# A change to a kernel

A Trainium2 kernel in raw Bass. Each change is traced through the code before it is run; then its result is given, and at the end why.

## The inputs

From the reference program:

~~~python
kernel_name = 'mk_conv_preact_d4_conv_nchw64_r2_d1e8b8'
~~~

The reference program's inputs, by name, type and shape:

~~~text
x: float32 [32, 32, 32, 32]
L0_conv_Wg: float32 [32, 8]
L0_conv_bg: float32 [8]
L0_conv_Wexp: float32 [8, 32, 32, 3, 3]
L0_conv_bexp: float32 [8, 32]
L1_conv_w_route: float32 [4, 32]
L1_conv_b_route: float32 [4]
L1_conv_w_experts: float32 [4, 32, 32, 3, 3]
L2_conv_codebook: float32 [512, 32]
L3_conv_w_grid: float32 [18, 32]
L3_conv_b_grid: float32 [18]
L3_conv_w_conv: float32 [32, 32, 3, 3]
~~~

## The kernel

This version passes the check below. Parts that the changes do not touch are left out, as marked.

~~~python
from contextlib import ExitStack
import numpy as np
import concourse.bass as bass
from concourse import mybir
ALU = mybir.AluOpType
ACT = mybir.ActivationFunctionType
AX = mybir.AxisListType
# ... lines 8 to 13 stand in the diff
GROUPS = B // IMG
P = IMG * C
# ... lines 16 to 26 left out
G1 = W + 2
TAPS = 9
CODES = 512
CCH = CODES // 128
TILES = PIX // 128
CORN = 4
TROWS = 9 * 128
XP3 = TROWS + G1 + 2
ROW = TAPS * CORN * C
TC = TAPS * C
# ... lines 37 to 42 stand in the diff
def build(nc, A, out):
    ctx = ExitStack()
    with ctx:
        def sb(name, shape, dt=F32):
            return ctx.enter_context(nc.sbuf_tensor(name, shape, dt))
        def bank(name):
            return ctx.enter_context(nc.psum_tensor(name, [128, 512], F32))
        def sem(name):
            return ctx.enter_context(nc.semaphore(name))
        ident = sb("ident_sb", [128, 128])
# ... lines 53 to 59 stand in the diff
        bexp = sb("bexp_sb", [128, 2])
        wg = sb("wg_sb", [3 * C, E0])
        bg = sb("bg_sb", [PATCHES, IMG, E0])
# ... lines 63 to 72 stand in the diff
        xres = sb("xres", [128, PIX])
        xfin = sb("xfin", [128, PIX])
        xlast = sb("xlast", [128, PIX])
# ... lines 76 to 79 left out
        nr = sb("nr", [128, 4])
# ... lines 81 to 92 stand in the diff
        rt_t = sb("rt_t", [IMG * E0, PATCHES])
# ... lines 94 to 99 left out
        xp1 = sb("xp1", [128, G1 * G1])
        sm1 = sb("sm1", [128, 4, E1])
# ... lines 102 to 108 stand in the diff
        xp3 = sb("xp3", [128, XP3])
        NK = IMG * TILES * TAPS
        pos = sb("pos", [128, 2, IMG, TILES * TAPS])
# ... lines 112 to 114 left out
        idx = sb("idx_sb", [128, IMG, TILES, TAPS])
        wq = sb("wq", [128, IMG, TILES, TAPS * CORN])
        idx_slot = sb("idx_slot", [128, TILES, TAPS], U32)
# ... lines 118 to 128 stand in the diff
        loaded = sem("loaded")
        zeroed = sem("zeroed")
        sq_ready = sem("sq_ready")
        norms_ready = sem("norms_ready")
# ... lines 133 to 162 left out
        score_done = sem("score_done")
        onehot_ready = sem("onehot_ready")
# ... lines 165 to 181 stand in the diff
        conv3_done = sem("conv3_done")
        fin_ready = sem("fin_ready")
        stored = sem("stored")
# ... lines 185 to 204 stand in the diff
            for dst, src in (
                (ident[:], A["ident"]), (pick[:], A["pick_expert"]), (sume[:], A["sum_experts"]),
                (same[:], A["same_image"]), (rank[:], A["first_rank"]), (grid[:], A["grid"]),
                (w0[:], A["Wexp"]), (bexp[:], A["bexp"]), (bg[:], A["bg"].partition_broadcast(PATCHES)),
            ):
                sp.dma_start(dst, src).then_inc(loaded, 16)
            sp.wait_ge(zeroed, 1)
            for i in range(IMG):
                r = slice(C * i, C * (i + 1))
                sp.dma_start(wgrid[r, 2 * TAPS * i:2 * TAPS * (i + 1)], A["w_grid"]).then_inc(loaded, 16)
            sp.dma_start(wg[2 * C:3 * C, :], A["Wg"]).then_inc(loaded, 16)
            def load_x(g):
# ... lines 217 to 225 stand in the diff
                sp.sem_inc(sp_passed, 1)
                sp.dma_start(win_dram.rearrange("i (c n) s -> (i c) (n s)", c=C),
                             win.rearrange("p n s -> p (n s)")).then_inc(win_out, 16)
                sp.wait_ge(win_out, 16 * (g + 1))
                sp.sem_inc(sp_passed, 1)
                sp.wait_ge(tabled[IMG - 1], 16 * g)
                sp.sem_inc(sp_passed, 1)
                for i in range(IMG):
                    for dy in range(3):
                        n = CUT if dy == 2 else CUT - 1
                        sp.dma_start(xs0[C * dy:C * (dy + 1), i, :, 0:n],
                                     win_dram[i].rearrange("(p c) s -> c p s", c=C)[:, :, dy * WIN:dy * WIN + n]
                                     ).then_inc(xs0_loaded, 16)
                sp.wait_ge(yc_done, NV * (g + 1) + AHEAD)
                sp.wait_ge(y_in, 16 * g)
                for i in range(IMG):
                    sp.dma_start(y_dram[i].rearrange("(p c) s -> c p s", c=C),
                                 yc[C * i:C * (i + 1), :].rearrange("c (p s) -> c p s", s=PS * PS)
# ... lines 244 to 296 stand in the diff
                r = slice(C * i, C * (i + 1))
                act.dma_start(wmix[r], A["w_mix"]).then_inc(loaded, 16)
# ... lines 299 to 306 stand in the diff
                act.dma_start(wc[0:n, r, :], A["w_conv"][128 * r:128 * r + n, :]).then_inc(loaded, 16)
            act.wait_ge(loaded, LOADS)
# ... lines 309 to 321 stand in the diff
                    for i in range(IMG):
                        n = IMG * (NV * g + v) + i
                        for h in range(2):
                            act.wait_ge(conv0_done, 2 * n + h + 1)
                            if h == 0:
# ... lines 327 to 398 stand in the diff
                for h in range(2):
                    dve.bn_stats(stats[:, h, :], src[:, h * 512:(h + 1) * 512])
# ... lines 401 to 403 left out
                dve.tensor_scalar(ve[:], mv[:, 1:2], EPS, None, ALU.add).then_inc(var_ready, 1)
# ... lines 405 to 412 left out
                dve.drain()
# ... lines 414 to 432 stand in the diff
                dve.drain()
# ... lines 434 to 442 left out
                dve.tensor_reduce(win[:, :, WIN * WIN].rearrange("p (v h) -> p v h", h=NV),
                                  bass.AP(a.tensor, a.offset, [a.ap[0], [PS * NV, NV], [1, NV], [NV, WIN]]),
                                  AX.X, ALU.add)
# ... lines 446 to 451 stand in the diff
                dve.drain()
# ... lines 453 to 456 left out
                dve.tensor_tensor(lg[:, 1], lg[:, 0], per_image(mx[:, 0]), ALU.subtract).then_inc(diff_ready, 1)
# ... lines 458 to 469 left out
                dve.tensor_tensor(lg[:, 5], lg[:, 4], per_image(mx[:, 1]), ALU.mult).then_inc(route_ready, 1)
                dve.wait_ge(route_t, g + 1)
                dve.tensor_copy(rt_t[:], P0[0:IMG * E0, 64:64 + PATCHES]).then_inc(route_t_sb, 1)
                dve.wait_ge(route_b, g + 1)
                dve.tensor_copy(rtb[:], P1[:, 0:2 * IMG * PATCHES].rearrange("p (k n) -> p k n", n=PATCHES)
# ... lines 475 to 480 stand in the diff
                        e = ex0[:, i % 2].rearrange("p h (n s) -> p h n s", s=PS * PS)
# ... lines 482 to 495 stand in the diff
                dve.tensor_reduce(sm1[:, 0, 0:1], grid1, AX.XY, ALU.add)
                dve.drain()
                dve.tensor_scalar(sm1[:, 3, :], wroute[:], sm1[:, 0, 0:1], 1.0 / PIX, ALU.mult, ALU.mult
                                  ).then_inc(pooled, 1)
                dve.wait_ge(rlog_ready, g + 1)
                dve.tensor_tensor(sm1[:, 1, :], P0[:, 0:E1], broute[:], ALU.add).then_inc(z_ready, 1)
                dve.wait_ge(ez_ready, g + 1)
                dve.tensor_scalar(sm1[:, 2, :], sm1[:, 2, :], 1.0, None, ALU.add)
                dve.drain()
                dve.reciprocal(sm1[:, 0, :], sm1[:, 2, :])
                dve.drain()
                dve.tensor_scalar(mix[:], wmix[:, 0, :], sm1[:, 0, 0:1], None, ALU.mult)
                for e in range(1, E1):
                    dve.drain()
                    dve.scalar_tensor_tensor(out=mix[:], in0=wmix[:, e, :], scalar=sm1[:, 0, e:e + 1], in1=mix[:],
                                             op0=ALU.mult, op1=ALU.add)
                dve.drain()
# ... lines 513 to 541 stand in the diff
                dve.drain()
                dve.tensor_tensor(xfin[:], xres[:], q2[:], ALU.add).then_inc(x3_ready, 1)
                dve.drain()
                dve.wait_ge(xs3_loaded, 16 * CORN * IMG * g)
                norm(g, 3, xfin[:], xp3[:, 0:G1 * G1].rearrange("p (h w) -> p h w", w=G1)[:, 1:H + 1, 1:W + 1]
                     ).then_inc(xn3_ready, 1)
                dve.wait_ge(off_done, g + 1)
                ht = TILES // 2
                for h in range(2):
                    for a in range(2):
                        src = PP[h][:, 0:ht * IMG * 2 * TAPS].rearrange(
# ... lines 553 to 560 stand in the diff
                                      grid[:, a:a + 1, :].broadcast_to([128, IMG, TILES * TAPS]), ALU.add)
# ... lines 562 to 588 left out
                for q in range(CORN):
                    wy = (far if q // 2 else over)[:, 1]
                    wx = (far if q % 2 else over)[:, 0]
                    dve.tensor_tensor(wq[:].rearrange("p i t (k q) -> p (i t k) q", q=CORN)[:, :, q], wx, wy, ALU.mult)
                dve.drain()
# ... lines 594 to 646 stand in the diff
                    m = pe.matmul(P0[0:PATCHES, E0 * i:E0 * (i + 1)], xs0[2 * C:3 * C, i, :, CUT - 1],
# ... lines 648 to 650 left out
                pe.sem_inc(pe_passed, 1)
                pe.transpose(P0[0:IMG * E0, 64:64 + PATCHES], lg[:, 5].rearrange("p i e -> p (i e)"),
                             ident[0:PATCHES, 0:PATCHES]).then_inc(route_t, 1)
                pe.wait_ge(route_t_sb, g + 1)
                pe.wait_ge(cells_sb, 3 * IMG * g)
# ... lines 656 to 659 left out
                pe.sem_inc(pe_passed, 1)
                def conv(v, i):
                    n = IMG * (NV * g + v) + i
                    pe.wait_ge(relu_done, 2 * (n - 1) + AHEAD)
# ... lines 664 to 670 left out
                def add_up(v, i):
                    n = IMG * (NV * g + v) + i
                    pe.wait_ge(gated, n + 1)
                    if i == 0:
                        pe.wait_ge(yc_done, NV * g + v + AHEAD)
# ... lines 676 to 679 left out
                with pe.Fori(0, NV) as v:
                    for i in range(IMG):
# ... lines 682 to 689 stand in the diff
                grid1 = xp1[:].rearrange("p (h w) -> p h w", w=G1)
                for h in range(2):
                    for k in range(TAPS):
# ... lines 693 to 747 stand in the diff
                    n = IMG * 2 * TAPS
# ... lines 749 to 778 stand in the diff
    pick = np.zeros((IMG * E0, 2 * IMG, 128), f)
# ... lines 780 to 791 left out
    return {
# ... lines 793 to 796 left out
        "code_iota": np.tile(np.arange(CODES, dtype=f), (128, 1)),
# ... lines 798 to 828 left out
~~~

## The check

Each version is built for the chip and then run in the instruction-level simulator with its race detector on. The run must end, and the outputs must be finite and agree with the reference within bounds. A version can fail by a data race, a semaphore race, a deadlock, NaN or inf, wrong values, a read of memory that it has not written, or a refusal by the build. The simulator fills memory that was never written with NaN and refuses most reads of bytes that still belong to an earlier tile.

## Change 1, to the kernel above

~~~diff
--- before.py
+++ after.py
@@ -8,6 +8,8 @@
 F32 = mybir.dt.float32
 I32 = mybir.dt.int32
 U32 = mybir.dt.uint32
+BF16 = mybir.dt.bfloat16
+F16 = mybir.dt.float16
 B, C, H, W = 32, 32, 32, 32
 PIX = H * W
 IMG = 4
@@ -37,6 +39,7 @@
 EPS = 1e-5
 AHEAD = 3
 STORED_AHEAD = 16 * (IMG + 1)
+PARTS = 3
 INPUTS = ["x", "Wg", "bg", "Wexp", "bexp", "w_route", "b_route", "w_mix", "codebook", "codebook_t",
           "w_grid", "b_grid", "w_conv", "ident", "pick_expert", "sum_experts", "same_image",
           "code_iota", "first_rank", "grid"]
@@ -53,7 +56,7 @@
         pick = sb("pick_sb", [IMG * E0, 2 * IMG, 128])
         sume = sb("sume_sb", [128, C])
         same = sb("same_sb", [128, 128])
-        iota = sb("iota_sb", [128, CODES])
+        iota = sb("iota_sb", [128, CODES], F16)
         rank = sb("rank_sb", [PATCHES, IMG, E0])
         grid = sb("grid_sb", [128, 2, TILES * TAPS])
         w0 = sb("w0", [3 * C, 3, 2, 128])
@@ -63,10 +66,10 @@
         wmix = sb("wmix", [128, E1, TC])
         wroute = sb("wroute", [128, E1])
         broute = sb("broute", [128, E1])
-        cb2 = sb("cb2", [C + 1, CODES])
-        cbsq = sb("cbsq", [C, CODES])
+        cb2 = sb("cb2", [128, CODES])
         negone = sb("negone", [C, 1])
-        codes = sb("codes", [128, CCH, C])
+        codes = sb("codes", [128, CCH * C])
+        codes_b = sb("codes_b", [128, PARTS, CCH * C], BF16)
         wgrid = sb("wgrid", [128, IMG * 2 * TAPS])
         bgrid = sb("bgrid", [128, 2 * TAPS])
         wc = sb("wc", [128, 3, C])
@@ -81,12 +84,12 @@
         xp0 = sb("xp0", [128, G0 * G0])
         arena = sb("arena", [128, IMG * PATCHES * CUT])
         xs0 = arena[0:3 * C, :].rearrange("p (i n s) -> p i n s", i=IMG, s=CUT)
-        onehot = arena[:, 0:2 * CODES].rearrange("p (b n) -> p b n", b=2)
-        onehot_t = arena[:, 2 * CODES:4 * CODES].rearrange("p (b n) -> p b n", b=2)
-        o3 = 4 * CODES
-        xs3 = arena[:, o3:o3 + 2 * TROWS].rearrange("p (b n) -> p b n", b=2)
-        o3 += 2 * TROWS
-        cells = arena[:, o3:o3 + TROWS]
+        xs3 = arena[:, 0:2 * TROWS].rearrange("p (b n) -> p b n", b=2)
+        cells = arena[:, 2 * TROWS:3 * TROWS]
+        cbsq = arena[0:C, 0:CODES]
+        iota_f = arena[:, CODES:2 * CODES]
+        qx = arena[:, 0:PIX].rearrange("p (t c) -> p t c", c=128)
+        codes_rest = arena[:, 2 * CODES:2 * CODES + CCH * C]
         rowsum = sb("rowsum", [128, G0, NV])
         lg = sb("lg", [PATCHES, 6, IMG, E0])
         mx = sb("mx", [PATCHES, 3, IMG])
@@ -102,7 +105,10 @@
         mix = sb("mix", [128, TC])
         bd1 = sb("bd1", [128, TAPS, 128])
         xn2 = sb("xn2", [128, PIX])
-        xs2 = sb("xs2", [C + 1, 2, 128])
+        xs2 = sb("xs2", [128, IMG, 128])
+        onehot = sb("onehot", [128, 2, CODES], BF16)
+        onehot_t = sb("onehot_t", [128, 2, CODES], BF16)
+        ident_b = sb("ident_b", [128, 128], BF16)
         top = sb("top", [128, 2, 8])
         code = sb("code", [128, 2, 8], U32)
         q2 = sb("q2", [128, PIX])
@@ -118,11 +124,12 @@
         w_slot = sb("w_slot", [128, TILES, TAPS * CORN])
         ring = sb("ring", [128, TILES, ROW])
         pair = sb("pair", [128, TAPS, 2, C])
-        samp = sb("samp", [128, 2, TC])
-        samp_t = sb("samp_t", [128, 3, 256])
+        samp = sb("samp", [128, TC])
+        samp_t = sb("samp_t", [128, 3, 128])
         fin = sb("fin", [128, PIX])
-        P0, P1, P2, P3, P4, PT, PT2, PO = [bank(f"bank{n}") for n in range(8)]
-        PP = [P0, P1, P2, P3]
+        P0, P1, P2, P3, P4, P5, PT, PO = [bank(f"bank{n}") for n in range(8)]
+        PP = [P0, P1, P2, P3, P4]
+        SCORES = [P0, P1, P3, P5]
         win_dram = nc.dram_tensor("windows", [IMG, C * PATCHES, WROW], F32).ap()
         y_dram = nc.dram_tensor("y_patches", [IMG, C * PATCHES, PS * PS], F32).ap()
         table = [nc.dram_tensor(f"cells_{i}", [TROWS, CORN * C], F32).ap() for i in range(IMG)]
@@ -165,17 +172,18 @@
         turned = sem("turned")
         turned_sb = sem("turned_sb")
         q_done = sem("q_done")
-        q_sb = sem("q_sb")
+        qx_ready = sem("qx_ready")
+        qx_turned = sem("qx_turned")
         xn3_ready = sem("xn3_ready")
         flat3_ready = sem("flat3_ready")
         off_done = sem("off_done")
-        off_read = sem("off_read")
         xs3_loaded = sem("xs3_loaded")
         cells_t = sem("cells_t")
         cells_sb = sem("cells_sb")
         tabled = [sem(f"tabled{i}") for i in range(IMG)]
         granted = sem("granted")
-        gathered = [sem(f"gathered{t}") for t in range(TILES)]
+        gathered = [sem("gathered_even"), sem("gathered_odd")]
+        tile_ready = sem("tile_ready")
         samp_ready = sem("samp_ready")
         samp_turned = sem("samp_turned")
         samp_sb = sem("samp_sb")
@@ -185,20 +193,15 @@
         pe_passed, dve_passed = sem("pe_passed"), sem("dve_passed")
         pool_passed, sp_passed = sem("pool_passed"), sem("sp_passed")
         block = ctx.enter_context(nc.Block())
-        def schedule(eng, front, late, back):
-            for part in front:
-                part(0)
-            late(0)
+        def schedule(eng, front, tile, end):
+            front(0, lambda i, t: None, lambda i: None)
             with eng.Fori(0, GROUPS - 1) as g:
-                for i in range(IMG):
-                    back(g, i, stage=True)
-                    if i < IMG - 1:
-                        front[i](g + 1)
-                late(g + 1)
+                front(g + 1, lambda i, t: tile(g, i, t), lambda i: end(g, i))
             for i in range(IMG):
-                back(GROUPS - 1, i, stage=i < IMG - 1)
-        def view0(t, i, v):
-            pass
+                tile(GROUPS - 1, i, 0)
+                with eng.Fori(1, TILES) as t:
+                    tile(GROUPS - 1, i, t)
+                end(GROUPS - 1, i)
         @block.sync
         def _(sp):
             sp.sem_inc(stored, STORED_AHEAD)
@@ -217,9 +220,8 @@
                 sp.wait_ge(x3_ready, g)
                 sp.dma_start(xres[:], A["x"].rearrange("(g p) n -> g p n", p=P)[bass.ds(g, 1)]
                              .rearrange("g p n -> (g p) n")).then_inc(x_loaded, 16)
-            def front0(g):
-                if isinstance(g, int):
-                    load_x(g)
+            def front(g, tile, end):
+                load_x(g)
                 sp.wait_ge(win_ready, g + 1)
                 sp.sem_inc(sp_passed, 1)
                 sp.wait_ge(xs0_loaded, 16 * 3 * IMG * g)
@@ -244,53 +246,63 @@
                                  ).then_inc(y_out, 16)
                 sp.wait_ge(y_out, 16 * IMG * (g + 1))
                 sp.dma_start(yb[:], y_dram.rearrange("i (c n) s -> (i c) (n s)", c=C)).then_inc(y_in, 16)
-            def front1(g):
+                end(0)
+                end(1)
+                def shift(i):
+                    if i >= 2:
+                        sp.wait_ge(cells_t, IMG * g + i - 1)
+                    for q in range(CORN):
+                        f = (q // 2) * G1 + q % 2
+                        sp.dma_start(xs3[C * q:C * (q + 1), i % 2, :],
+                                     xp3[C * i:C * (i + 1), f:f + TROWS]).then_inc(xs3_loaded, 16)
+                def write_table(i):
+                    sp.wait_ge(cells_sb, 3 * (IMG * g + i + 1))
+                    sp.sem_inc(sp_passed, 1)
+                    if not isinstance(g, int):
+                        sp.wait_ge(samp_ready, TILES * (IMG * (g - 1) + i + 1))
+                        sp.sem_inc(sp_passed, 1)
+                    sp.dma_start(table[i].rearrange("(n p) c -> p n c", p=128),
+                                 cells.rearrange("p (n c) -> p n c", c=128)).then_inc(tabled[i], 16)
+                sp.wait_ge(xn3_ready, g + 1)
+                shift(0)
+                shift(1)
+                for i in range(IMG):
+                    write_table(i)
+                    if i + 2 < IMG:
+                        shift(i + 2)
+                    if i == 0:
+                        end(2)
+                end(3)
+            def tile(g, i, t):
                 pass
-            def write_table(g, i):
-                sp.wait_ge(xn3_ready, g + 1)
-                if i >= 2:
-                    sp.wait_ge(cells_t, IMG * g + i - 1)
-                for q in range(CORN):
-                    f = (q // 2) * G1 + q % 2
-                    sp.dma_start(xs3[C * q:C * (q + 1), i % 2, :],
-                                 xp3[C * i:C * (i + 1), f:f + TROWS]).then_inc(xs3_loaded, 16)
-                sp.wait_ge(cells_sb, 3 * (IMG * g + i + 1))
-                sp.sem_inc(sp_passed, 1)
-                if isinstance(g, int):
-                    assert g == 0
-                else:
-                    sp.wait_ge(samp_ready, TILES * (IMG * (g - 1) + i + 1))
-                    sp.sem_inc(sp_passed, 1)
-                sp.dma_start(table[i].rearrange("(n p) c -> p n c", p=128),
-                             cells.rearrange("p (n c) -> p n c", c=128)).then_inc(tabled[i], 16)
-            def front2(g):
-                for i in range(IMG - 1):
-                    write_table(g, i)
-            def late(g):
-                write_table(g, IMG - 1)
-            def back(g, i, stage):
-                if i == 0 and not isinstance(g, int):
-                    load_x(g + 1)
-                sp.wait_ge(fin_ready, TILES // 2 * (IMG * g + i + 1) + AHEAD)
+            def end(g, i):
+                sp.wait_ge(fin_ready, TILES * (IMG * g + i + 1))
                 sp.wait_ge(stored, 16 * (IMG * g + i) + STORED_AHEAD)
                 rows = A["out"].rearrange("(n p) m -> n p m", p=C)
                 sp.dma_start(rows[bass.ds(IMG * g + i, 1)].rearrange("n p m -> (n p) m"),
                              fin[C * i:C * (i + 1), :]).then_inc(stored, 16)
-            schedule(sp, [front0, front1, front2], late, back)
+            schedule(sp, front, tile, end)
             sp.wait_ge(stored, 16 * B + STORED_AHEAD)
         @block.gpsimd
         def _(pool):
+            def seen(n):
+                pool.wait_ge(gathered[n % 2], 16 * TAPS * (TILES * IMG // 2 * g + n // 2 + 1))
+                pool.sem_inc(tile_ready, 1)
             with pool.Fori(0, GROUPS) as g:
                 for i in range(IMG):
                     pool.wait_ge(tabled[i], 16 * (g + 1))
                     for t in range(TILES):
-                        pool.wait_ge(granted, IMG * TILES * g + TILES * i + t + 1)
+                        n = TILES * i + t
+                        pool.wait_ge(granted, IMG * TILES * g + n + 1)
                         pool.sem_inc(pool_passed, 1)
                         for k in range(TAPS):
                             pool.indirect_dma_start(
                                 ring[:, t, CORN * C * k:CORN * C * (k + 1)], None, table[i],
                                 bass.IndirectOffsetOnAxis(ap=idx_slot[:, t, k:k + 1], axis=0),
-                            ).then_inc(gathered[t], 16)
+                            ).then_inc(gathered[t % 2], 16)
+                        if n > 0:
+                            seen(n - 1)
+                seen(IMG * TILES - 1)
         @block.scalar
         def _(act):
             for i in range(IMG):
@@ -299,8 +311,9 @@
                 act.dma_start(wroute[r], A["w_route"]).then_inc(loaded, 16)
             act.dma_start(broute[:], A["b_route"].partition_broadcast(128)).then_inc(loaded, 16)
             act.dma_start(cb2[0:C, :], A["codebook_t"]).then_inc(loaded, 16)
-            act.dma_start(codes[:], A["codebook"].rearrange("(k p) c -> p k c", p=128)).then_inc(loaded, 16)
-            act.dma_start(iota[:], A["code_iota"]).then_inc(loaded, 16)
+            act.dma_start(codes[:].rearrange("p (k c) -> p k c", c=C),
+                          A["codebook"].rearrange("(k p) c -> p k c", p=128)).then_inc(loaded, 16)
+            act.dma_start(iota_f, A["code_iota"]).then_inc(loaded, 16)
             act.dma_start(bgrid[:], A["b_grid"].partition_broadcast(128)).then_inc(loaded, 16)
             for r in range(3):
                 n = min(128, TC - 128 * r)
@@ -309,13 +322,14 @@
             act.sem_inc(relu_done, AHEAD)
             act.sem_inc(turned_sb, AHEAD)
             act.sem_inc(yc_done, AHEAD)
-            act.sem_inc(q_sb, AHEAD)
-            act.sem_inc(samp_sb, AHEAD)
             def root(g, n):
                 act.wait_ge(var_ready, 4 * g + n + 1)
                 act.activation(sd[:], ve[:], ACT.Sqrt).then_inc(sd_ready, 1)
-            def front0(g):
+            def front(g, tile, end):
+                tile(0, 0)
                 root(g, 0)
+                tile(0, 1)
+                tile(0, 2)
                 act.wait_ge(diff_ready, g + 1)
                 act.activation(lg[:, 2], lg[:, 1], ACT.Exp).then_inc(exp_ready, 1)
                 def row(v):
@@ -327,72 +341,83 @@
                                 act.wait_ge(sum0_done, n - 1 + AHEAD)
                             act.activation(ex0[:, i % 2, h, :], PP[2 * (i % 2) + h][:, 0:ROWN], ACT.Relu,
                                            bias=bexp[:, h:h + 1]).then_inc(relu_done, 1)
+                        if i == 1:
+                            tile(0, v + 3)
                     act.wait_ge(sum0_done, IMG * (NV * g + v + 1) + AHEAD)
                     act.wait_ge(win_out, 16 * (g + 1))
                     act.copy(yc[:, bass.ds(v * ROWN, ROWN)], P4[:, 0:ROWN]).then_inc(yc_done, 1)
                 with act.Fori(0, NV) as v:
                     row(v)
-            def front1(g):
+                for t in range(TILES // 2):
+                    tile(1, t)
                 root(g, 1)
                 act.wait_ge(z_ready, g + 1)
                 act.activation(sm1[:, 2, :], sm1[:, 1, :], ACT.Exp, scale=-1.0).then_inc(ez_ready, 1)
+                for t in range(TILES // 2, TILES):
+                    tile(1, t)
                 root(g, 2)
                 act.wait_ge(xn2_ready, g + 1)
                 def stage(t, i):
                     n = IMG * (TILES * g + t) + i
-                    act.wait_ge(score_done, n - 1 + AHEAD)
-                    act.copy(xs2[0:C, i % 2, :], xn2[C * i:C * (i + 1), bass.ds(128 * t, 128)]
+                    act.wait_ge(score_done, n - 3 + AHEAD)
+                    act.copy(xs2[0:C, i, :], xn2[C * i:C * (i + 1), bass.ds(128 * t, 128)]
                              ).then_inc(staged2, 1)
                 def turn(t, i):
                     n = IMG * (TILES * g + t) + i
                     act.wait_ge(turned, n + 1 + AHEAD)
                     act.wait_ge(q_done, n - 1 + AHEAD)
-                    act.copy(onehot_t[:, i % 2, :], PP[2 + i % 2][:, :]).then_inc(turned_sb, 1)
-                def out_q(t):
+                    act.copy(onehot_t[:, i % 2, :], P2[:, :]).then_inc(turned_sb, 1)
+                def codes_out(t):
                     act.wait_ge(q_done, IMG * (TILES * g + t + 1) + AHEAD)
-                    act.copy(q2[:, bass.ds(128 * t, 128)], P4[:, 0:128]).then_inc(q_sb, 1)
-                stage(0, 0)
-                stage(0, 1)
-                def body(t, last):
+                    act.copy(qx[:, bass.ds(t, 1), :].rearrange("p a c -> p (a c)"), P4[:, 0:128]).then_inc(qx_ready, 1)
+                def body(t, first, last):
                     for i in range(IMG):
-                        if i + 2 < IMG:
-                            stage(t, i + 2)
+                        if i == 0:
+                            stage(t, IMG - 1)
                         elif not last:
-                            stage(t + 1, i + 2 - IMG)
+                            stage(t + 1, i - 1)
                         turn(t, i)
-                    out_q(t)
-                with act.Fori(0, TILES - 1) as t:
-                    body(t, False)
-                body(TILES - 1, True)
-            def cells_copy(g, i):
-                n = IMG * g + i
-                for b in range(3):
-                    act.wait_ge(cells_t, n + 1)
-                    if b == 0:
-                        if i > 0:
-                            act.wait_ge(tabled[i - 1], 16 * (g + 1))
-                        else:
-                            act.wait_ge(tabled[IMG - 1], 16 * g)
-                    m = 512 if b < 2 else 128
-                    act.copy(cells[:, 512 * b:512 * b + m], PP[1 + b][:, 0:m]).then_inc(cells_sb, 1)
-            def front2(g):
+                        if i == 1:
+                            tile(2, t)
+                            if not first:
+                                codes_out(t - 1)
+                for i in range(IMG - 1):
+                    stage(0, i)
+                body(0, True, False)
+                with act.Fori(1, TILES - 1) as t:
+                    body(t, False, False)
+                body(TILES - 1, False, True)
+                codes_out(TILES - 1)
                 root(g, 3)
                 act.wait_ge(xn3_ready, g + 1)
                 act.copy(xn2[:].rearrange("p (h w) -> p h w", w=W),
                          xp3[:, 0:G1 * G1].rearrange("p (h w) -> p h w", w=G1)[:, 1:H + 1, 1:W + 1]
                          ).then_inc(flat3_ready, 1)
-                for i in range(IMG - 1):
-                    cells_copy(g, i)
-            def late(g):
-                cells_copy(g, IMG - 1)
-            def back(g, i, stage):
-                with act.Fori(0, TILES // 2) as p:
-                    n = TILES // 2 * (IMG * g + i) + p
-                    act.wait_ge(samp_turned, 2 * n + 2 + AHEAD)
-                    act.wait_ge(conv3_done, n + AHEAD)
-                    act.copy(samp_t[:, 0:2, :], PT[:, :].rearrange("p (r n) -> p r n", r=2)).then_inc(samp_sb, 1)
-                    act.copy(samp_t[0:C, 2, :], PT2[0:C, 0:256]).then_inc(samp_sb, 1)
-            schedule(act, [front0, front1, front2], late, back)
+                def cells_copy(i):
+                    for b in range(3):
+                        act.wait_ge(cells_t, IMG * g + i + 1)
+                        if b == 0:
+                            if i > 0:
+                                act.wait_ge(tabled[i - 1], 16 * (g + 1))
+                            else:
+                                act.wait_ge(tabled[IMG - 1], 16 * g)
+                        m = 512 if b < 2 else 128
+                        act.copy(cells[:, 512 * b:512 * b + m], PP[2 + b][:, 0:m]).then_inc(cells_sb, 1)
+                cells_copy(0)
+                cells_copy(1)
+                for t in range(TILES):
+                    tile(3, t)
+                    if t in (2, 5):
+                        cells_copy(2 if t == 2 else 3)
+            def tile(g, i, t):
+                n = TILES * (IMG * g + i) + t
+                act.wait_ge(samp_turned, n + 1)
+                act.wait_ge(conv3_done, n)
+                act.copy(samp_t[:, 0:2, :], PT[:, 0:256].rearrange("p (r n) -> p r n", r=2)).then_inc(samp_sb, 1)
+                act.copy(samp_t[0:C, 2, :], PT[0:C, 256:384]).then_inc(samp_sb, 1)
+            def end(g, i):
+                pass
+            schedule(act, front, tile, end)
         @block.vector
         def _(dve):
             def norm(g, n, src, dst):
@@ -414,19 +439,28 @@
                 return dve.tensor_scalar(dst, src if len(dst.shape) == 2 else src.rearrange("p (h w) -> p h w", w=W),
                                          mv[:, 0:1], nr[:, 3:4], ALU.subtract, ALU.mult)
             dve.sem_inc(onehot_ready, AHEAD)
-            dve.sem_inc(fin_ready, AHEAD)
-            for t in (wgrid, xp0, xp1, xp3, bd1):
-                dve.memset(t[:], 0.0)
+            for t in (wgrid[:], xp0[:], xp1[:], xp3[:], bd1[:], xs2[:], cb2[C:2 * C, :], cb2[2 * C:, :]):
+                dve.memset(t, 0.0)
+            dve.drain()
             dve.memset(xs2[C:C + 1, :, :], 1.0)
             dve.memset(negone[:], -1.0)
             dve.drain()
             dve.sem_inc(zeroed, 1)
             dve.wait_ge(loaded, LOADS)
-            dve.tensor_tensor(cbsq[:], cb2[0:C, :], cb2[0:C, :], ALU.mult).then_inc(sq_ready, 1)
+            dve.tensor_copy(iota[:], iota_f)
+            dve.tensor_copy(ident_b[:], ident[:])
+            for k in range(PARTS):
+                dve.tensor_copy(codes_b[:, k, :], codes[:] if k == 0 else codes_rest)
+                dve.drain()
+                if k < PARTS - 1:
+                    dve.tensor_tensor(codes_rest, codes[:] if k == 0 else codes_rest, codes_b[:, k, :], ALU.subtract)
+                    dve.drain()
+            dve.tensor_tensor(cbsq, cb2[0:C, :], cb2[0:C, :], ALU.mult).then_inc(sq_ready, 1)
             dve.wait_ge(norms_ready, 1)
             dve.tensor_copy(cb2[C:C + 1, :], P0[C:C + 1, :])
             dve.tensor_scalar(cb2[0:C, :], cb2[0:C, :], 2.0, None, ALU.mult)
-            def front0(g):
+            def front(g, tile, end):
+                tile(0, 0)
                 dve.wait_ge(x_loaded, 16 * (g + 1))
                 grid0 = xp0[:].rearrange("p (h w) -> p h w", w=G0)
                 norm(g, 0, xres[:], grid0[:, 1:H + 1, 1:W + 1])
@@ -446,6 +480,8 @@
                 dve.drain()
                 dve.tensor_scalar(win[:, :, WIN * WIN], win[:, :, WIN * WIN], 1.0 / (WIN * WIN), None, ALU.mult
                                   ).then_inc(win_ready, 1)
+                tile(0, 1)
+                tile(0, 2)
                 dve.wait_ge(logit_ready, g + 1)
                 dve.tensor_tensor(lg[:, 0], P0[0:PATCHES, 0:IMG * E0].rearrange("p (i e) -> p i e", i=IMG),
                                   bg[:], ALU.add)
@@ -475,6 +511,7 @@
                                 ).then_inc(route_ready, 1)
                 dve.drain()
                 with dve.Fori(0, NV) as v:
+                    tile(0, v + 3)
                     for i in range(IMG):
                         n = IMG * (NV * g + v) + i
                         dve.wait_ge(relu_done, 2 * (n + 1) + AHEAD)
@@ -482,14 +519,15 @@
                         r = rtb[:, 2 * i:2 * i + 2, bass.ds(NV * v, NV)].unsqueeze(3)
                         dve.tensor_tensor(e, e, r.broadcast_to([128, 2, NV, PS * PS]), ALU.mult
                                           ).then_inc(gated, 1)
+                end(0)
+                for t in range(TILES // 2):
+                    tile(1, t)
                 dve.wait_ge(y_in, 16 * (g + 1))
                 for v in range(H // PS):
                     x = xres[:, PS * W * v:PS * W * (v + 1)].rearrange("p (r h q) -> p r h q", r=PS, q=PS)
                     y = yb[:, ROWN * v:ROWN * v + PS * PS * (W // PS)].rearrange("p (h r q) -> p r h q", r=PS, q=PS)
                     dve.tensor_tensor(x, x, y, ALU.add)
                 dve.drain()
-            def front1(g):
-                dve.wait_ge(off_done, g)
                 grid1 = xp1[:].rearrange("p (h w) -> p h w", w=G1)[:, 1:H + 1, 1:W + 1]
                 norm(g, 1, xres[:], grid1)
                 dve.drain()
@@ -513,29 +551,39 @@
                 for i in range(IMG):
                     r = slice(C * i, C * (i + 1))
                     dve.tensor_copy(bd1[r, :, r], mix[r, :].rearrange("p (k o) -> p k o", o=C)).then_inc(bd_ready, 1)
+                for t in range(TILES // 2, TILES):
+                    tile(1, t)
                 for h in range(2):
                     dve.wait_ge(conv1_done, 2 * g + h + 1)
                     x = xres[:, 512 * h:512 * (h + 1)]
                     dve.tensor_tensor(x, x, PP[1 + h][:, :], ALU.add).then_inc(x2_ready, 1)
-                dve.drain()
+                end(1)
+                dve.drain()
+                dve.wait_ge(off_done, g)
                 norm(g, 2, xres[:], xn2[:]).then_inc(xn2_ready, 1)
                 def unit(t, i):
                     n = IMG * (TILES * g + t) + i
                     dve.wait_ge(score_done, n + 1 + AHEAD)
                     dve.sem_inc(dve_passed, 1)
-                    dve.max(top[:, i % 2, :], PP[i % 2][:, :])
+                    dve.max(top[:, i % 2, :], SCORES[i][:, :])
                     dve.drain()
-                    dve.max_index(code[:, i % 2, :], top[:, i % 2, :], PP[i % 2][:, :])
+                    dve.max_index(code[:, i % 2, :], top[:, i % 2, :], SCORES[i][:, :])
                     dve.drain()
                     dve.wait_ge(turned, n - 1 + AHEAD)
                     dve.tensor_scalar(onehot[:, i % 2, :], iota[:], code[:, i % 2, 0:1], None, ALU.is_equal
                                       ).then_inc(onehot_ready, 1)
-                with dve.Fori(0, TILES) as t:
+                def units(t):
+                    tile(2, t)
                     for i in range(IMG):
                         unit(t, i)
-            def front2(g):
-                dve.wait_ge(q_sb, TILES * (g + 1) + AHEAD)
-                dve.tensor_tensor(q2[:], q2[:], xn2[:], ALU.subtract)
+                units(0)
+                with dve.Fori(1, TILES) as t:
+                    units(t)
+                end(2)
+                for h in range(2):
+                    c = slice(512 * h, 512 * (h + 1))
+                    dve.wait_ge(qx_turned, 2 * g + h + 1)
+                    dve.tensor_tensor(q2[:, c], PP[h][:, :], xn2[:, c], ALU.subtract)
                 dve.tensor_copy(xlast[P - C:P, :], xfin[P - C:P, :]) if not isinstance(g, int) else None
                 dve.drain()
                 dve.tensor_tensor(q2[:], q2[:], xn2[:], ALU.add)
@@ -553,8 +601,7 @@
                             "p (t i k a) -> p a i t k", t=ht, i=IMG, a=2)[:, a]
                         dst = pos[:, a].rearrange("p i (t k) -> p i t k", k=TAPS)[:, :, ht * h:ht * (h + 1), :]
                         b = bgrid[:].rearrange("p (k a) -> p a k", a=2)[:, a].unsqueeze(1).unsqueeze(1)
-                        dve.tensor_tensor(dst, src, b.broadcast_to([128, IMG, ht, TAPS]), ALU.add
-                                          ).then_inc(off_read, 1)
+                        dve.tensor_tensor(dst, src, b.broadcast_to([128, IMG, ht, TAPS]), ALU.add)
                 dve.drain()
                 for a in range(2):
                     dve.tensor_tensor(pos[:, a], pos[:, a],
@@ -594,53 +641,53 @@
                 if isinstance(g, int):
                     for t in range(TILES):
                         stage_slot(0, t)
+                for t in range(TILES):
+                    tile(3, t)
+                end(3)
             def stage_slot(i, t):
-                dve.tensor_copy(w_slot[:, t, :], wq[:, i, t, :])
-                dve.tensor_scalar(idx_slot[:, t, :], idx[:, i, t, :], float(G1 + 1), None, ALU.add
-                                  ).then_inc(granted, 1)
-            def late(g):
-                pass
-            def back(g, i, stage):
-                def residual(p):
-                    n = TILES // 2 * (IMG * g + i) + p
-                    dve.wait_ge(conv3_done, n + 1 + AHEAD)
-                    if p == 0:
-                        dve.wait_ge(stored, 16 * (IMG * (g - 1) + i + 1) + STORED_AHEAD)
-                    src = xlast if i == IMG - 1 and not (isinstance(g, int)) else xfin
-                    r = slice(C * i, C * (i + 1))
-                    c = slice(256 * p, 256 * (p + 1))
-                    dve.tensor_tensor(fin[r, c], src[r, c], PO[r, 0:256], ALU.add).then_inc(fin_ready, 1)
-                for t in range(TILES):
-                    n = TILES * (IMG * g + i) + t
-                    dve.wait_ge(gathered[t], 16 * TAPS * (IMG * g + i + 1))
-                    s = ring[:, t, :].rearrange("p (n c) -> p n c", c=C)
-                    w = w_slot[:, t, :].unsqueeze(2).broadcast_to([128, TAPS * CORN, C])
-                    dve.tensor_tensor(s, s, w, ALU.mult)
-                    dve.drain()
-                    s = ring[:, t, :].rearrange("p (k y n) -> p k y n", k=TAPS, y=2)
-                    dve.tensor_tensor(pair[:].rearrange("p k x c -> p k (x c)"), s[:, :, 0], s[:, :, 1], ALU.add)
-                    dve.drain()
-                    if stage:
-                        stage_slot((i + 1) % IMG, t)
-                    dve.wait_ge(samp_turned, n - 1 + AHEAD)
-                    dve.tensor_tensor(samp[:, t % 2, :].rearrange("p (k c) -> p k c", c=C), pair[:, :, 0], pair[:, :, 1],
-                                      ALU.add).then_inc(samp_ready, 1)
-                    dve.drain()
-                    if t % 2 and t > 1:
-                        residual(t // 2 - 1)
-                residual(TILES // 2 - 1)
-            schedule(dve, [front0, front1, front2], late, back)
+                dve.tensor_copy(w_slot[:, bass.ds(t, 1), :], wq[:, i, bass.ds(t, 1), :])
+                dve.tensor_scalar(idx_slot[:, bass.ds(t, 1), :], idx[:, i, bass.ds(t, 1), :], float(G1 + 1), None,
+                                  ALU.add).then_inc(granted, 1)
+            def residual(g, i, t):
+                dve.wait_ge(conv3_done, TILES * (IMG * g + i) + t + 1)
+                src = xlast if i == IMG - 1 and not isinstance(g, int) else xfin
+                r = slice(C * i, C * (i + 1))
+                dve.tensor_tensor(fin[r, bass.ds(128 * t, 128)], src[r, bass.ds(128 * t, 128)], PO[r, 0:128],
+                                  ALU.add).then_inc(fin_ready, 1)
+            def tile(g, i, t):
+                first = isinstance(t, int) and t == 0
+                n = TILES * (IMG * g + i) + t
+                dve.wait_ge(tile_ready, n + 1)
+                s = ring[:, bass.ds(t, 1), :].rearrange("p a (n c) -> p (a n) c", c=C)
+                w = w_slot[:, bass.ds(t, 1), :].rearrange("p a n -> p (a n)").unsqueeze(2)
+                dve.tensor_tensor(s, s, w.broadcast_to([128, TAPS * CORN, C]), ALU.mult)
+                dve.drain()
+                s = ring[:, bass.ds(t, 1), :].rearrange("p a (k y n) -> p (a k) y n", k=TAPS, y=2)
+                dve.tensor_tensor(pair[:].rearrange("p k x c -> p k (x c)"), s[:, :, 0], s[:, :, 1], ALU.add)
+                dve.drain()
+                if not (isinstance(g, int) and i == IMG - 1):
+                    stage_slot((i + 1) % IMG, t)
+                dve.wait_ge(samp_turned, n)
+                dve.tensor_tensor(samp[:].rearrange("p (k c) -> p k c", c=C), pair[:, :, 0], pair[:, :, 1],
+                                  ALU.add).then_inc(samp_ready, 1)
+                if first:
+                    dve.wait_ge(stored, 16 * (IMG * (g - 1) + i + 1) + STORED_AHEAD)
+                else:
+                    residual(g, i, t - 1)
+            def end(g, i):
+                residual(g, i, TILES - 1)
+            schedule(dve, front, tile, end)
         @block.tensor
         def _(pe):
             pe.sem_inc(sum0_done, AHEAD)
             pe.sem_inc(score_done, AHEAD)
             pe.sem_inc(q_done, AHEAD)
             pe.sem_inc(turned, AHEAD)
-            pe.sem_inc(samp_turned, AHEAD)
-            pe.sem_inc(conv3_done, AHEAD)
             pe.wait_ge(sq_ready, 1)
-            pe.matmul(P0[C:C + 1, :], negone[:], cbsq[:], start=True, stop=True).then_inc(norms_ready, 1)
-            def front0(g):
+            pe.matmul(P0[C:C + 1, :], negone[:], cbsq, start=True, stop=True).then_inc(norms_ready, 1)
+            def front(g, tile, end):
+                for t in range(3):
+                    tile(0, t)
                 pe.wait_ge(xs0_loaded, 16 * 3 * IMG * (g + 1))
                 pe.sem_inc(pe_passed, 1)
                 for i in range(IMG):
@@ -682,8 +729,12 @@
                         conv(v, i)
                         if i:
                             add_up(v, i - 1)
+                        if i == 1:
+                            tile(0, v + 3)
                     add_up(v, IMG - 1)
-            def front1(g):
+                end(0)
+                for t in range(TILES // 2):
+                    tile(1, t)
                 pe.wait_ge(pooled, g + 1)
                 pe.matmul(P0[:, 0:E1], same[:], sm1[:, 3, :], start=True, stop=True).then_inc(rlog_ready, 1)
                 pe.wait_ge(bd_ready, IMG * (g + 1))
@@ -693,55 +744,59 @@
                         y = H // 2 * h + k // 3
                         m = pe.matmul(PP[1 + h][:, :], bd1[:, k, :], grid1[:, y:y + H // 2, k % 3:k % 3 + W],
                                       start=(k == 0), stop=(k == TAPS - 1))
+                        if k == TAPS // 2:
+                            tile(1, TILES // 2 + 2 * h)
                     m.then_inc(conv1_done, 1)
+                    tile(1, TILES // 2 + 2 * h + 1)
+                end(1)
                 pe.wait_ge(x2_ready, 2 * (g + 1))
                 def scores(t, i):
                     n = IMG * (TILES * g + t) + i
                     pe.wait_ge(staged2, n + 1)
-                    pe.wait_ge(onehot_ready, n - 1 + AHEAD)
-                    pe.matmul(PP[i % 2][:, :], xs2[:, i % 2, :], cb2[:], start=True, stop=True).then_inc(score_done, 1)
+                    pe.wait_ge(onehot_ready, n - 3 + AHEAD)
+                    pe.matmul(SCORES[i][:, :], xs2[:, i, :], cb2[:], start=True, stop=True).then_inc(score_done, 1)
                 def turn(t, i):
                     n = IMG * (TILES * g + t) + i
                     pe.wait_ge(onehot_ready, n + 1 + AHEAD)
-                    pe.wait_ge(turned_sb, n - 1 + AHEAD)
+                    pe.wait_ge(turned_sb, n + AHEAD)
                     for c in range(CCH):
-                        m = pe.transpose(PP[2 + i % 2][:, 128 * c:128 * (c + 1)],
-                                         onehot[:, i % 2, 128 * c:128 * (c + 1)], ident[:])
+                        m = pe.matmul(P2[:, 128 * c:128 * (c + 1)], onehot[:, i % 2, 128 * c:128 * (c + 1)],
+                                      ident_b[:], start=True, stop=True)
                     m.then_inc(turned, 1)
                 def pick_code(t, i):
                     n = IMG * (TILES * g + t) + i
                     pe.wait_ge(turned_sb, n + 1 + AHEAD)
                     if i == 0:
-                        pe.wait_ge(q_sb, TILES * g + t + AHEAD)
+                        pe.wait_ge(qx_ready, TILES * g + t)
                     for c in range(CCH):
-                        m = pe.matmul(P4[C * i:C * (i + 1), 0:128], codes[:, c, :],
-                                      onehot_t[:, i % 2, 128 * c:128 * (c + 1)],
-                                      start=(c == 0), stop=(c == CCH - 1))
+                        for k in range(PARTS):
+                            m = pe.matmul(P4[:, C * i:C * (i + 1)], onehot_t[:, i % 2, 128 * c:128 * (c + 1)],
+                                          codes_b[:, k, C * c:C * (c + 1)],
+                                          start=(c == 0 and k == 0), stop=(c == CCH - 1 and k == PARTS - 1))
                     m.then_inc(q_done, 1)
                 def body(t, first):
                     for i in range(IMG):
                         scores(t, i)
-                        if i > 0 or not first:
-                            turn(t if i else t - 1, (i - 1) % IMG)
-                        if i > 1 or not first:
-                            pick_code(t if i > 1 else t - 1, (i - 2) % IMG)
+                        if i >= 2 or not first:
+                            turn(t if i >= 2 else t - 1, (i - 2) % IMG)
+                        if i >= 3 or not first:
+                            pick_code(t if i >= 3 else t - 1, (i - 3) % IMG)
+                        if i == 1:
+                            tile(2, t)
                 body(0, True)
                 with pe.Fori(1, TILES) as t:
                     body(t, False)
+                turn(TILES - 1, IMG - 2)
+                pick_code(TILES - 1, IMG - 3)
                 turn(TILES - 1, IMG - 1)
                 pick_code(TILES - 1, IMG - 2)
                 pick_code(TILES - 1, IMG - 1)
-            def table_t(g, i):
-                n = IMG * g + i
-                pe.wait_ge(xs3_loaded, 16 * CORN * (n + 1))
-                if i == 0:
-                    pe.wait_ge(off_read, 4 * (g + 1))
-                pe.wait_ge(cells_sb, 3 * n)
-                for c in range(TROWS // 128):
-                    m = pe.transpose(PP[1 + c // 4][:, 128 * (c % 4):128 * (c % 4 + 1)],
-                                     xs3[:, i % 2, 128 * c:128 * (c + 1)], ident[:])
-                m.then_inc(cells_t, 1)
-            def front2(g):
+                pe.wait_ge(qx_ready, TILES * (g + 1))
+                for t in range(TILES):
+                    m = pe.transpose(PP[t // 4][:, 128 * (t % 4):128 * (t % 4 + 1)], qx[:, t, :], ident[:])
+                    if t % 4 == 3:
+                        m.then_inc(qx_turned, 1)
+                end(2)
                 pe.wait_ge(flat3_ready, g + 1)
                 ht = TILES // 2
                 for t in range(TILES):
@@ -749,30 +804,40 @@
                     m = pe.matmul(PP[t // ht][:, n * (t % ht):n * (t % ht + 1)],
                                   xn2[:, 128 * t:128 * (t + 1)], wgrid[:], start=True, stop=True)
                 m.then_inc(off_done, 1)
-                for i in range(IMG - 1):
-                    table_t(g, i)
-            def late(g):
-                table_t(g, IMG - 1)
-            def back(g, i, stage):
-                with pe.Fori(0, TILES // 2) as p:
-                    n = TILES // 2 * (IMG * g + i) + p
-                    for j in range(2):
-                        pe.wait_ge(samp_ready, 2 * n + j + 1)
-                        if j == 0:
-                            pe.wait_ge(samp_sb, 2 * n + AHEAD)
-                        for r in range(2):
-                            pe.transpose(PT[:, 256 * r + 128 * j:256 * r + 128 * (j + 1)],
-                                         samp[:, j, 128 * r:128 * (r + 1)], ident[:])
-                        pe.transpose(PT2[0:C, 128 * j:128 * (j + 1)], samp[:, j, 256:TC], ident[:]
-                                     ).then_inc(samp_turned, 1)
-                    pe.wait_ge(samp_sb, 2 * (n + 1) + AHEAD)
-                    pe.wait_ge(fin_ready, n + AHEAD)
-                    for r in range(3):
-                        k = min(128, TC - 128 * r)
-                        m = pe.matmul(PO[C * i:C * (i + 1), 0:256], wc[0:k, r, :], samp_t[0:k, r, :],
-                                      start=(r == 0), stop=(r == 2))
-                    m.then_inc(conv3_done, 1)
-            schedule(pe, [front0, front1, front2], late, back)
+                def table_t(i):
+                    pe.wait_ge(xs3_loaded, 16 * CORN * (IMG * g + i + 1))
+                    pe.wait_ge(cells_sb, 3 * (IMG * g + i))
+                    for c in range(TROWS // 128):
+                        m = pe.transpose(PP[2 + c // 4][:, 128 * (c % 4):128 * (c % 4 + 1)],
+                                         xs3[:, i % 2, 128 * c:128 * (c + 1)], ident[:])
+                    m.then_inc(cells_t, 1)
+                table_t(0)
+                table_t(1)
+                for t in range(TILES):
+                    tile(3, t)
+                    if t in (2, 5):
+                        table_t(2 if t == 2 else 3)
+                end(3)
+            def convolve(g, i, t):
+                n = TILES * (IMG * g + i) + t
+                pe.wait_ge(samp_sb, 2 * (n + 1))
+                pe.wait_ge(fin_ready, n)
+                for r in range(3):
+                    k = min(128, TC - 128 * r)
+                    m = pe.matmul(PO[C * i:C * (i + 1), 0:128], wc[0:k, r, :], samp_t[0:k, r, :],
+                                  start=(r == 0), stop=(r == 2))
+                m.then_inc(conv3_done, 1)
+            def tile(g, i, t):
+                if not (isinstance(t, int) and t == 0):
+                    convolve(g, i, t - 1)
+                pe.wait_ge(samp_ready, TILES * (IMG * g + i) + t + 1)
+                for r in range(3):
+                    k = min(128, TC - 128 * r)
+                    m = pe.transpose(PT[0:k, 128 * r:128 * (r + 1)], samp[:, 128 * r:128 * r + k], ident[:])
+                m.then_inc(samp_turned, 1)
+            def end(g, i):
+                convolve(g, i, TILES - 1)
+            schedule(pe, front, tile, end)
 LOADS = 16 * (10 + IMG + 2 * IMG + 5 + 3)
 def constants():
     f = np.float32
~~~

### Trace

1. The diff, hunk by hunk.
 - Dtypes BF16 and F16 and `PARTS = 3`; `iota` becomes F16; `cb2` grows to 128 rows; `codes` is flattened; `codes_b` is new.
 - The arena is remapped: `xs3` at 0, `cells` after it, and `cbsq`, `iota_f`, `qx`, `codes_rest` as aliases.
 - `xs2` gets four slots of 128 rows; `onehot`, `onehot_t`, `ident_b` become bf16 tensors; `samp` and `samp_t` are halved.
 - Banks are renamed: P5 replaces PT2, and `SCORES = [P0, P1, P3, P5]`.
 - Semaphores: `qx_ready`, `qx_turned`, `tile_ready` are new, `gathered` shrinks to two, `q_sb` and `off_read` go.
 - `schedule` now threads `tile`/`end` of group g-1 through `front(g)`; every engine but GpSimd is rewritten to it.

2. Arena lifetimes. `xs3` covers columns 0 to 2303 and `cells` 2304 to 3455 (TROWS = 1152). `xs0` fills rows 0 to 95 over IMG*PATCHES*CUT columns. `qx` lies in 0 to 1023. Can `xs0` of group g+1 be loaded over live `xs3` or `cells`? SP waits `tabled[IMG - 1]` at 16*g before the loads, and that table write read `cells` after all transposes of `xs3`. Closed. `qx` is written by ACT in phase 2, after the patch convolutions have read `xs0`: `y_in` follows `yc_done`, which follows the matmuls. Closed.

3. `xs3` over `qx`: SP's `shift(0)` waits `xn3_ready` g+1. That follows `x3_ready` on DVE, which follows `qx_turned` 2g+2, after PE has read all of `qx`. Closed. Rows 32q only reach CORN*C = 128, so `xs3` is fully written.

4. Setup aliases. `iota_f` is loaded by DMA into arena columns 512 to 1023, all rows; `codes_rest` is at 1024 to 1151, `cbsq` at 0 to 511. DVE waits LOADS, then copies. Does the first `xs0` load overwrite them early? It needs `win_ready` 1, which DVE raises after all setup, including `norms_ready`. So the PE's read of `cbsq` is finished too. Closed.

5. `LOADS` is unchanged at 16*(10 + IMG + 2*IMG + 5 + 3). The five loads keep their count: cb2, codes, iota, bgrid, broute. Closed.

6. `cb2` rows 32 and up. The memsets take `cb2[C:2 * C, :]` and `cb2[2 * C:, :]`, starting at 32 and 64, with 32 and 64 partitions. Rows 0 to 31 come from DMA, row 32 from P0 later. `xs2` is zeroed whole, drained, then row 32 set to 1.0. ACT writes `xs2[0:C, i, :]` after `loaded`; ACT's first write follows `xn2_ready`, hence the memsets. Scores contract K = 128 with zeros beyond row 32. Closed. `cb2[C:C+1]` copy and the scaling are ordered before PE by `xn2_ready`, `staged2`.

7. Semaphore starts. `samp_turned`, `conv3_done`, `samp_sb`, `fin_ready` lose AHEAD everywhere. DVE tile: `samp_turned` >= n; ACT: n+1 and `conv3_done` >= n; PE convolve: `samp_sb` 2(n+1), `fin_ready` >= n. PE's transpose into PT for tile n follows convolve n-1, which waited `samp_sb` 2n, so PT is free. When t = 0, `end` of the previous image did convolve. PE always places `end(i)` before `tile(i+1, 0)`. Closed. SP: `fin_ready` >= TILES*(IMG*g+i+1). Closed.

8. Gather counts. Tile n in a group goes to `gathered[n % 2]` with TAPS DMAs of 16. `seen(n)` waits 16*TAPS*(16g + n//2 + 1), with TILES*IMG//2 = 16. Can tile n+2's gathers feed the same semaphore before the wait for n? Pool issues tile n+1, then `seen(n)`, then n+2. So no. Closed. The last is `seen(31)` before the next group's n = 0, an even slot, whose predecessor 30 was seen. Closed.

9. Deadlock on grants. Pool for tile n waits `granted`, raised by `stage_slot((i+1)%IMG, t)` in DVE tile (i, t), needing `tile_ready` n+1, that is `seen(n)`. `seen(n)` comes after `granted` of n+1 and its gather. Grant for tile n+1 was made at DVE tile n+1-8, so it is satisfied within a group. At i = 3 the staging is for image 0 of group g+1's positions: in `front(g+1)`, `tile(3, t)` runs after `idx` of g+1 is computed. So `seen(24..31)` of group g needs grants of image 3, made at image 2. `seen(31)` needs none more. Closed.

10. `tabled[i]` at 16*(g+1) for pool image i. SP writes table[i] of g+1 waiting `samp_ready` TILES*(IMG*(g)+i+1): for i = 3 in front(g+1) it must follow DVE `tile(3)` of group g. DVE tile 3 needs gathers from table[3] of g, already written. SP's `write_table(2)` needs `samp_ready` for image 2, done in phase 2. `cells_copy(2)` on ACT waits `cells_t`, PE `table_t(2)` after tile(3,2), needing `cells_sb` of image 1 and `xs3` shift(2), which waits `cells_t` of image 0. Closed. ACT `cells_copy(2)` waits `tabled[1]`, already possible. `cells_copy(3)` needs `tabled[2]`, needing samp_ready of image 2. Closed. Positions agree: PE and ACT both insert at t = 2 and 5.

11. Order of `wq` and `idx` overwrites: `stage_slot` for image 3 happens in tile(2, t), before phase 3 rewrites them, on the same engine; last read is long past with drains between. Closed. `pos` reads off banks PP[0], PP[1]; `off_read` is gone. `table_t` uses PP[2..4], disjoint. P0 is next written by logits of g+1, P1 by its `pick` matmuls.

12. P0 in the next group: PE writes P0 after `xs0_loaded`, which needs `win_ready` g+1, after the DVE reads of off results. Closed. P2 to P4 are read by ACT `cells_copy(3)`; PE conv into PP[2] at n = first waits `relu_done` of earlier units only, but `xs0` loading waits `tabled[3]` 16*g, after `cells_sb`. Closed.

13. Conv1 writes PP[1], PP[2], after ex0 phase: P1 and P2 were read by ACT relu, and `bd_ready` follows `y_in`. Closed. SCORES i = 0..3 in P0, P1, P3, P5: P0 was read by `z_ready`; P1 and P2 by x2. P3 read by relu earlier. `x2_ready` covers. P2 first turn waits `turned_sb` n + AHEAD, `onehot_ready`. Closed.

14. Phase 2 pipeline. scores n waits `onehot_ready` n-3+AHEAD, i.e. n-3 units done, so slot i's previous unit n-4 is read. DVE unit n waits `turned` n-1. PE turn(n-2) sits after scores(n). ACT stage for n waits score n-3 done: slot free. pick n-3 follows turn n-2 on PE; turn n-2 waits `turned_sb` n-2, so onehot_t of n-3 already copied. ACT turn n waits `q_done` n-1: unit n-2 picked. PE pick(n-2) follows turn(n-1). Needs `turned_sb` n-1. No cycle. 

15. Inserted tile(2,t): PE after i = 1 of body t, having done scores 4t+1, turn 4t-1, pick 4t-2. DVE tile(2,t) precedes unit(t,0). ACT tile(2,t) follows turn(t,1), which needs PE turn(4t+1), issued at i = 3, after PE's `tile(2, t)`. PE `tile(2,t)` does convolve(t-1), waiting `samp_sb` of t-1, given by ACT tile(2,t-1). That needs only the previous trip. DVE tile(2,t) waits `samp_turned` n (t-1) and `residual(t-1)`, waiting convolve t-1 done, on PE's tile(2,t). PE reaches it after scores 4t+1, turn 4t-1, pick 4t-2. Those need `staged2` 4t+1, whose ACT stage follows turn(t-1,2) and precedes turn(t-1,3) [stage(t,2) there], so fine; turn 4t-1 needs `onehot_ready` of unit 4t-1, done in DVE's previous trip. `onehot_ready` 4t-2 for scores is fine. Closed. Then `codes_out(t - 1)` on ACT at i = 1 follows tile(2, t), needing q of 4t-1, picked on PE at i = 2; turn(t,1) is done at i = 3 anyway. PE pick(t,0) at i = 3 waits `qx_ready` TILES*g+t, that is codes_out(t-1), which ACT runs after turn(t,1), needing PE turn(4t+1), issued at i = 3 before pick(4t). Closed; ACT tile(2,t) needs `samp_turned`, already issued.

16. First trip t = 0: `end(1)` on PE precedes; ACT's body(0) has tile(2,0) after turn(0,1). Tail: pick order 29, 30, 31. PE's remaining picks: after body, turn 30, pick 29, turn 31, pick 30, 31. Closed.

17. New operands. `P4[:, C*i:C*(i+1)]` accumulates 12 matmuls, start on the first only; groups close one after another, so clearing bits by the zero region (PSUM page of the Trainium skill) hurts no open group. bf16 inputs are both bf16. Three bf16 parts carry about 24 bits. f16 iota is exact to 511: f16 holds integers to 2048. `is_equal` takes `code[:, i % 2, 0:1]` as u32, as before; the scalar may keep its own dtype. Transposing by bf16 matmul gives exact 0 and 1.

18. Does `qx` layout fit? `qx[:, t, :]` is pixel × (image, channel), transposed into PP[t//4], giving q2 as 128 channels × pixels. PP[0], PP[1] hold scores last read by unit(7,0) and (7,1); PE waits `qx_ready`, after q_done. Closed. Next `off` matmuls overwrite P0 and P1 after `flat3_ready`, following `xn3_ready`, after the q2 reads. Closed.

19. `xres` reload: SP `load_x(g)` waits `x3_ready` g. `xp3` overwrite waits `xs3_loaded`. `xfin` rewritten in phase 3 while image 3 of the old group remains: `xlast` copies its rows before, and end(2) came before. `residual` picks `xlast` for nonint g; for the final group, integer, `xfin` stays. Closed.

20. ACT's tile(0, v+3) sits after relu of i = 1; PE's after add_up(v,0) at i = 1; DVE's before gating i = 0. PE convolve(v+2) needs `samp_sb` from ACT's previous tile. PE add_up(v,0) waits `gated`, after DVE's tile(0,v+3), which waits `residual(v+2)`: `conv3_done`, which PE issues only in tile(0, v+3), after add_up(v,0). Does this cycle? DVE tile order: `samp_ready` first, then residual(t-1) waiting `conv3_done` for tile t-1. PE at i = 1: conv(v,1), then `add_up(v, 0)` waiting `gated` n+1, then tile(0, v+3) with convolve(v+2). DVE must gate (v,0) after residual(v+2). So DVE waits PE's convolve(v+2), and PE waits DVE's gate.

21. Check the convolve's place again: PE's tiles 0 to 2 are issued at the front, carrying convolve 0 and 1. Convolve(2) comes only in tile(0, 3), at v = 0, i = 1. In DVE, `tile(0, v + 3)` precedes the `for i` loop, and tile(0,3) ends with `residual(g, i, 2)`, waiting `conv3_done` for tile 2. Printed PE order in the loop: `conv(v, i)`, `if i: add_up(v, i - 1)`, then `if i == 1: tile(0, v + 3)`. `add_up` has `pe.wait_ge(gated, n + 1)` printed. With v = 0, i = 0 the gate is raised by DVE only after tile(0,3). The cycle stands, for the first looped front (g+1 = 1); in front(0) tiles are no-ops.

22. Weighing. Data ordering and bank reuse closed. The mutual wait between DVE `residual` (`conv3_done` 3) and PE `add_up(0,0)` (`gated`) is on every schedule, since both are in-order streams. The forecast is a hang in the second group.

Verdict before the run: it deadlocks (chance of passing: 6 in 100).

### Result

The version failed with a semaphore race.

~~~text
SemaphoreRace: PE (I-4282) waits for semaphore $144 xs3_loaded >= 64, which can be met by SP (I-100) (incremented it to 16), SP (I-101) (incremented it to 32), SP (I-102) (incremented it to 48), SP (I-103) (incremented it to 64) and also by SP (I-104) (incremented it to 80), SP (I-105) (incremented it to 96), SP (I-106) (incremented it to 112), SP (I-107) (incremented it to 128): on hardware the wait may pass after either.
~~~

## Trying a fix

PE's wait for `xs3_loaded` >= 64 is `table_t(0)` of the first group: 16 * CORN * 1. SP's I-100 to I-103 are `shift(0)`; I-104 to I-107, which raise it to 128, are `shift(1)`. The change issues both back to back, where `write_table` used to wait `cells_sb` between them. Completions of `shift(1)` can therefore fill the 64 while rows of `shift(0)` are missing. Each of the two `xs3` slots can get its own count; SP waiting between shifts would drop the prefetch. `shift(i + 2)` already waits `cells_t`. DVE's total must be split likewise.

Behind it stands the cycle of steps 20 and 21: PE's `add_up(v, 0)` needs `gated`, while DVE's `residual` needs `conv3_done` from PE's later `tile(0, v + 3)`. Moving that tile ahead of `add_up` would break it.

~~~diff
--- before.py
+++ after.py
@@ -178,5 +178,5 @@
         flat3_ready = sem("flat3_ready")
         off_done = sem("off_done")
-        xs3_loaded = sem("xs3_loaded")
+        xs3_loaded = [sem("xs3_loaded_even"), sem("xs3_loaded_odd")]
         cells_t = sem("cells_t")
         cells_sb = sem("cells_sb")
@@ -255,5 +255,5 @@
                         f = (q // 2) * G1 + q % 2
                         sp.dma_start(xs3[C * q:C * (q + 1), i % 2, :],
-                                     xp3[C * i:C * (i + 1), f:f + TROWS]).then_inc(xs3_loaded, 16)
+                                     xp3[C * i:C * (i + 1), f:f + TROWS]).then_inc(xs3_loaded[i % 2], 16)
                 def write_table(i):
                     sp.wait_ge(cells_sb, 3 * (IMG * g + i + 1))
@@ -591,5 +591,6 @@
                 dve.tensor_tensor(xfin[:], xres[:], q2[:], ALU.add).then_inc(x3_ready, 1)
                 dve.drain()
-                dve.wait_ge(xs3_loaded, 16 * CORN * IMG * g)
+                for b in range(2):
+                    dve.wait_ge(xs3_loaded[b], 16 * CORN * (IMG // 2) * g)
                 norm(g, 3, xfin[:], xp3[:, 0:G1 * G1].rearrange("p (h w) -> p h w", w=G1)[:, 1:H + 1, 1:W + 1]
                      ).then_inc(xn3_ready, 1)
@@ -728,8 +729,8 @@
                     for i in range(IMG):
                         conv(v, i)
+                        if i == 1:
+                            tile(0, v + 3)
                         if i:
                             add_up(v, i - 1)
-                        if i == 1:
-                            tile(0, v + 3)
                     add_up(v, IMG - 1)
                 end(0)
@@ -806,5 +807,5 @@
                 m.then_inc(off_done, 1)
                 def table_t(i):
-                    pe.wait_ge(xs3_loaded, 16 * CORN * (IMG * g + i + 1))
+                    pe.wait_ge(xs3_loaded[i % 2], 16 * CORN * (IMG // 2 * g + i // 2 + 1))
                     pe.wait_ge(cells_sb, 3 * (IMG * g + i))
                     for c in range(TROWS // 128):
~~~

Each parity gains 64 per shift. Its next shift follows `cells_t` within a group, or DVE's counted wait and `xn3_ready` across groups, so no wait can be met by a later load. The early PE tile needs only `samp_sb` of the previous tile and `samp_ready`, both raised before the gate, which breaks the cycle. One semaphore is added, after several were dropped. The main risk is a second race or deadlock in the rewritten pipeline, or a bound missed by the bf16 codes. Chance of passing: 77 in 100.

The patched version passed the check.

The run confirms that neither the race nor the hang remains; the patched version was not run on a chip, and neither hunk was tested alone. The patch cures the shared count and keeps both shifts in flight. Both of DVE's waits on `xs3_loaded` are more than needed, so "must be split" is too strong: SP loads `xs0` only after `tabled[IMG - 1]` has reached 16 * g, which follows all shifts of the group before, and DVE's wait for `route_t` follows those loads. The forecast's "needs only" is false: `convolve` also has `pe.wait_ge(fin_ready, n)`, met by the previous tile's `residual`.

## Why change 1 failed

The deciding rule is in the message and in the DMA page of the Trainium skill: DMAs in flight that share a semaphore can fill each other's count, and nothing orders their completion across engines. In the earlier kernel `write_table(g, i)` waited for `cells_sb` of image i before the next image's shift, which protected this wait. In the failing version, on hardware, PE could transpose rows of `xs3` not yet landed (not run).

The trace in hindsight. Steps 3 and 10 handled the shifts but never put the count question to `xs3_loaded`. Step 3 closed on buffer lifetime (`xn3_ready` before `shift(0)`), and step 10 followed `shift(2)` only for deadlock. Step 8 asked exactly the right question of `gathered`; it had to be asked of `xs3_loaded` too.

Steps 20 and 21 stand as a second fault by the printed lines, which no run shown reports. The patched version lacks that cycle, because PE's tile, with its `convolve`, now comes before `add_up(v, 0)`. Step 22 forecast only this looped-group hang, although the race at g = 0 comes earlier, and its "Data ordering and bank reuse closed" is false for the data in `xs3`. Step 15 also misplaces a stage: `stage(t, 1)`, which scores 4t+1 needs, comes before `turn(t - 1, 2)`, and it is `stage(t, 2)` that lies between `turn(t - 1, 2)` and `turn(t - 1, 3)`; its conclusion is not affected.

To carry over. When a change lets a second batch of DMAs start before the first batch's consumer has waited, recount every wait on a semaphore the batches share, and ask whether the later batch can supply the count.
